# A change to a kernel

A Trainium2 kernel in raw Bass. Each change is traced through the code before it is run; then its result is given, and at the end why.

## The inputs

From the reference program:

~~~python
kernel_name = 'mk_conv_seq_d4_conv_nchw16_r4_045031'
~~~

The reference program's inputs, by name, type and shape:

~~~text
x: float32 [16, 16, 32, 32]
L0_conv_pn_g: float32 [1024]
L0_conv_pn_b: float32 [1024]
L0_conv_Wqk_p: float32 [1024, 2048]
L0_conv_Wv_p: float32 [1024, 1024]
L0_conv_conv_p_w: float32 [128, 1, 3, 3]
L0_conv_conv_p_b: float32 [128]
L0_conv_Wout_p: float32 [1024, 1024]
L0_conv_pln_g: float32 [1024]
L0_conv_pln_b: float32 [1024]
L0_conv_Wqk_w: float32 [1024, 2048]
L0_conv_wn_g: float32 [16384]
L0_conv_wn_b: float32 [16384]
L0_conv_Wv_w: float32 [16384, 1024]
L0_conv_conv_w_w: float32 [128, 1, 3, 3]
L0_conv_conv_w_b: float32 [128]
L0_conv_Wout_w: float32 [1024, 16384]
L1_conv_w1: float32 [16, 16, 3, 3]
L1_conv_b1: float32 [16]
L1_conv_w2: float32 [16, 16, 3, 3]
L1_conv_b2: float32 [16]
L2_conv_w1: float32 [16, 16, 3, 3]
L2_conv_b1: float32 [16]
L2_conv_w2: float32 [16, 16, 3, 3]
L2_conv_b2: float32 [16]
L3_conv_alpha_param: float32 []
L3_conv_beta_param: float32 []
~~~

## The kernel

This version passes the check below. Parts that the changes do not touch are left out, as marked.

~~~python
from contextlib import ExitStack
import concourse.bass as bass
from concourse import mybir
F32 = mybir.dt.float32
ALU = mybir.AluOpType
ACT = mybir.ActivationFunctionType
AX = mybir.AxisListType
P = 128
B, C, S = 16, 16, 32
HEADS = 8
PS = 8
PPW = S // PS
TOK = B * PPW * PPW
PD = PS * PS * C
WD = S * S * C
DH = PD // HEADS
KC = PD // P
TT = TOK // P
NBLK = TT * HEADS
BL = B // TT
G = 4
RG = S // G
WP = S + 2
ROWF = WP * B
ROW = S * B
NSLOT = 4
SLOTF = KC * 1024
PREFIX = ["q", "V0", "V1", "k", "V2", "V3", "V4", "v", "V5", "V6", "V7", "o", "wq", "wk"]
NV = WD // P // KC
NO = WD // 1024
V_FIRST = 8
STEPS = 10
NCH = 4
SLOTS = STEPS * NCH
LN_EPS, D_EPS, DT = 1e-5, 1e-6, 0.01
NCONV = 4
PARAMS = [("pn_g", KC), ("pn_b", KC), ("pln_g", KC), ("pln_b", KC), ("wn_g", P), ("wn_b", P),
# ... lines 38 to 41 left out
    COL[_n] = (_at, _at + _w)
    _at += _w
NPARAM = _at
MATS = ["SV", "DV", "SS", "-SS", "DS", "2DS", "DD", "2DD"]
def build(nc, x_patch, x_window, x_conv, params, wqk_p, wv_p, wout_p, wqk_w, wv_w, wout_w,
          conv_band, conv_halo, vmats, edge, y_rows, out):
    with ExitStack() as ctx:
        def sb(name, cols):
            return ctx.enter_context(nc.sbuf_tensor(name, [P, cols], F32))
        def sem(name):
            return ctx.enter_context(nc.semaphore(name))
        ring = sb("ring", NSLOT * SLOTF)
        prm = sb("prm", NPARAM)
        ones = sb("ones", P)
        xw = sb("xw", P * B + B)
        xa = sb("xa", G * ROWF)
        reg_a = sb("reg_a", 2048)
        reg_b = sb("reg_b", 2048)
        reg_c = sb("reg_c", 2048)
        reg_d = sb("reg_d", G * ROWF)
# ... lines 62 to 65 left out
        bank = ctx.enter_context(nc.psum_tensor("bank", [P, 8, 512], F32))
        def par(name):
            a, b = COL[name]
            return prm[:, a:b]
# ... lines 70 to 86 left out
        def sm(cols):
            at[0] += cols
            return small[:, at[0] - cols:at[0]]
# ... lines 90 to 97 left out
        dst = sm(TOK // 4)
# ... lines 99 to 102 left out
        ld_band, ld_vm = sem("ld_band"), sem("ld_vm")
# ... lines 104 to 106 left out
        ve = {n: sem("ve_" + n) for n in (
            "order", "consts", "patch_part", "patch_centred", "fl", "win_sums", "win_centred", "win_sq_sums", "xw", "pl_sums",
            "pl_sq_sums", "pln", "negmax", "prob", "pf", "dsl", "stage", "conv", "bank_turn", "img",
            "clip1", "clip2", "slope", "outer", "cross", "hn", "kh", "cliph", "diff", "clipd", "u", "pad", "fin", "u0")}
        ac = {n: sem("ac_" + n) for n in (
            "order", "patch_sq", "patch_std", "fl", "win_sq", "win_std", "pl_std", "qkv", "vt", "exp", "pt", "rows",
            "wwk", "wv", "conv", "evac1", "evac2", "sqr", "lnw", "psq", "w15", "lnd", "inv", "beta", "x3")}
        po = {n: sem("po_" + n) for n in ("zero", "stat", "bandz", "padz", "a", "t", "s", "cxy", "m", "absum", "nk")}
        halo_x, halo_y = sem("halo_x"), sem("halo_y")
        st_rows, ld_u, st_out = sem("st_rows"), [sem(f"ld_u{x}") for x in range(NCH)], sem("st_out")
        block = ctx.enter_context(nc.Block())
        stat = reg_e
        STATF = KC * B + B
        stat_v = [reg_e[:, 1024 + m * STATF:1024 + (m + 1) * STATF] for m in range(4)]
        CB = (RG + 2) * C
        bands = reg_c[:, 0:3 * NCONV * CB].rearrange("p (m n) -> p m n", n=CB)
        hmats = xw[:, 0:NCONV * P].rearrange("p (m n) -> p m n", n=P)
        halo_of = {0: reg_e[:, :].rearrange("p (g n) -> p g n", g=G), 1: reg_f[:, :].rearrange("p (g n) -> p g n", g=G)}
        la = [0]
        def arena(cols):
            la[0] += cols
            return ring[:, la[0] - cols:la[0]]
        u = arena(NCH * ROWF).rearrange("p (x w b) -> p x w b", x=NCH, b=B)
        x3 = arena(NCH * ROW).rearrange("p (x n) -> p x n", x=NCH)
        vm = arena(2 * len(MATS) * P).rearrange("p (m n) -> p m n", n=P)
        edge_m = arena(P)
        dual = lambda cols: [arena(cols) for _ in range(2)]
        h_t = dual(ROWF)
        h_a = [reg_d[:, n * ROWF:(n + 1) * ROWF] for n in range(4)]
        h_s = [xa[:, n * ROWF:(n + 1) * ROWF] for n in range(4)]
        fld = dual(5 * ROW)
        sqs = dual(3 * ROW)
        cxy, mxy, slope = dual(ROW), dual(ROW), dual(ROW)
        ab, abs_ = dual(2 * ROW), dual(ROW)
        num = dual(2 * ROW)
        lnw = [arena(ROW)] * 2
        den, inv = dual(2 * ROW), dual(2 * ROW)
        kh = num
        hb, dif = dual(ROW), dual(ROW)
        assert la[0] <= NSLOT * SLOTF
        def result(x):
            return kh[x // 2][:, (x % 2) * ROW:(x % 2 + 1) * ROW]
        def mat(name, first):
            return vm[:, MATS.index(name) + (0 if first else len(MATS)), :]
        def slot_ready(eng, k):
            eng.wait_ge(ld_slot[k % NSLOT], 16 * (k // NSLOT + 1))
        k0 = len(PREFIX)
        k1 = k0 + NV - V_FIRST
        U_PREFIX = V_FIRST + 2
        U_V = U_PREFIX + NV - V_FIRST
        U_ALL = U_V + NO
# ... lines 158 to 167 left out
        def _(sp):
            sp.dma_start(reg_a[:, :], x_patch).then_inc(ld_patch, 16)
            sp.dma_start(xw[:, 0:P * B], x_window).then_inc(ld_win, 16)
            vslot = 0
            for k, kind in enumerate(PREFIX + ["V"] * NSLOT):
                if k >= NSLOT:
                    sp.wait_ge(*released[k - NSLOT])
                if kind in ("q", "k"):
                    n0 = 0 if kind == "q" else PD
                    src = wqk_p.rearrange("(p k) n -> p k n", k=KC)[:, :, n0:n0 + PD]
                elif kind == "v":
                    src = wv_p.rearrange("(p k) n -> p k n", k=KC)
                elif kind == "o":
                    src = wout_p.rearrange("(h d) n -> d h n", d=DH)
                elif kind in ("wq", "wk"):
                    src = wqk_w[("wq", "wk").index(kind)].rearrange("p (k n) -> p k n", k=KC)
                else:
                    src = wv_w[vslot].rearrange("p (k n) -> p k n", k=KC)
                    vslot += 1
                sp.dma_start(slot[k % NSLOT], src).then_inc(ld_slot[k % NSLOT], 16)
            with sp.Fori(1, (NV - V_FIRST) // NSLOT) as i:
                for m in range(NSLOT):
                    sp.wait_ge(pe["slot_used"], i * NSLOT + (U_PREFIX + m - NSLOT + 1))
                    r = (k0 + m) % NSLOT
                    sp.dma_start(ring[:, r * SLOTF:(r + 1) * SLOTF], wv_w[i * NSLOT + (V_FIRST + m)]).then_inc(ld_slot[r], 16)
            with sp.Fori(0, NO // NSLOT) as i:
                for m in range(NSLOT):
                    sp.wait_ge(pe["slot_used"], i * NSLOT + (U_V + m - NSLOT + 1))
                    r = (k1 + m) % NSLOT
                    sp.dma_start(ring[:, r * SLOTF:(r + 1) * SLOTF], wout_w[i * NSLOT + m]).then_inc(ld_slot[r], 16)
            sp.wait_ge(pe["slot_used"], U_ALL)
            sp.dma_start(vm, vmats.rearrange("p (m n) -> p m n", n=P)).then_inc(ld_vm, 16)
            sp.dma_start(edge_m, edge).then_inc(ld_vm, 16)
            for layer in range(NCONV):
                src, halo, hs = (xa4, halo_of[0], halo_x) if layer % 2 == 0 else (xb4, halo_of[1], halo_y)
                if layer == 0:
                    sp.wait_ge(ve["stage"], NO)
                    sp.wait_ge(po["zero"], 4)
                elif layer % 2 == 0:
                    sp.wait_ge(ve["conv"], G * layer // 2)
                else:
                    sp.wait_ge(ac["conv"], G * (layer + 1) // 2)
                for dw in range(3):
                    sp.dma_start(halo[dw * C:(dw + 1) * C, 1:G, :],
                                 src[P - C:P, 0:G - 1, dw:dw + S, :].rearrange("p g w b -> p g (w b)")).then_inc(hs, 16)
                    sp.dma_start(halo[(3 + dw) * C:(4 + dw) * C, 0:G - 1, :],
                                 src[0:C, 1:G, dw:dw + S, :].rearrange("p g w b -> p g (w b)")).then_inc(hs, 16)
            for g in range(G):
                sp.wait_ge(ve["conv"], G * NCONV // 2 - G + g + 1)
                sp.dma_start(y_rows[:, g * RG:(g + 1) * RG, :].rearrange("c r n -> r c n"),
                             xa4[:, g, 1:S + 1, :].rearrange("p w b -> p (w b)")).then_inc(st_rows, 16)
            sp.wait_ge(st_rows, 16 * G)
            for x in range(NCH):
                sp.dma_start(x3[:, x, :], y_rows[x * 4:(x + 1) * 4].rearrange("c h n -> (c h) n")).then_inc(ld_u[x], 16)
            for x in range(NCH):
                sp.wait_ge(ve["fin"], x + 1)
                sp.dma_start(out[x * P:(x + 1) * P, :], result(x)).then_inc(st_out, 16)
            sp.wait_ge(st_out, 16 * NCH)
        @block.tensor
        def _(te):
            def used(ins):
                ins.then_inc(pe["slot_used"], 1)
            def all_sum(dst, src, ready, value, signal):
                te.wait_ge(ready, value)
                te.matmul(dst, ones[:, :], src, start=True, stop=True).then_inc(pe[signal], 1)
            def project_t(k, first):
                slot_ready(te, k)
                for h in range(HEADS):
# ... lines 236 to 246 left out
            def thin(k, lhs, b_, n0, start, stop):
                for c in range(KC):
                    for j in range(4):
                        ins = te.matmul(bank[32 * j:32 * j + 32, b_, n0:n0 + 256], lhs(c),
                                        slot[k % NSLOT][:, c, 256 * j:256 * j + 256],
                                        start=start and c == 0, stop=stop and c == KC - 1, skip_group_check=True)
                return ins
            def v_slot(s):
                k = PREFIX.index(f"V{s}")
                slot_ready(te, k)
                used(thin(k, lambda c: xw[:, (s * KC + c) * B:(s * KC + c) * B + 2 * B], 7, 0, s == 0, False))
# ... lines 258 to 350 left out
            for layer in range(NCONV):
                src, halo, hs = (xa4, halo_of[0], halo_x) if layer % 2 == 0 else (xb4, halo_of[1], halo_y)
                b0 = 4 * (layer % 2)
                for g in range(G):
                    if layer:
                        te.wait_ge(ve["conv"] if layer % 2 == 0 else ac["conv"],
                                   G * layer // 2 - G + g + 1 if layer % 2 == 0 else G * (layer // 2) + g + 1)
                    for dw in range(3):
# ... lines 359 to 361 left out
                for g in range(G):
                    te.matmul(bank[:, b0 + g, :], hmats[0:6 * C, layer, :], halo[0:6 * C, g, :],
                              start=False, stop=True).then_inc(pe["conv"], 1)
            def fields(k, c, first, wait):
                par_ = c % 2
                a3 = h_a[c].rearrange("p (w b) -> p w b", b=B)
                s3 = h_s[c].rearrange("p (w b) -> p w b", b=B)
                b1 = 5 * par_
                te.wait_ge(po["a"], k + 1)
                if wait:
                    te.wait_ge(ac["evac1"], k - 1)
                te.matmul(bank[:, b1, :], mat("SV", first), a3[:, 1:S + 1], start=True, stop=True)
                for n, (m, sh) in enumerate((("DS", 0), ("2DS", 1), ("DS", 2))):
                    te.matmul(bank[:, b1 + 2, :], mat(m, first), a3[:, sh:sh + S], start=(n == 0), stop=(n == 2))
                te.wait_ge(po["s"], k + 1)
                te.matmul(bank[:, b1 + 1, :], mat("DV", first), s3[:, 1:S + 1],
                          start=True, stop=True).then_inc(pe["fld1"], 1)
                if wait or c:
                    te.wait_ge(ac["evac2"], k)
                for n, (m, sh) in enumerate((("DD", 0), ("2DD", 1), ("DD", 2))):
                    te.matmul(bank[:, 3, :], mat(m, first), s3[:, sh:sh + S], start=(n == 0), stop=(n == 2))
                te.matmul(bank[:, 4, :], mat("SS", first), a3[:, 2:S + 2], start=True, stop=False)
                te.matmul(bank[:, 4, :], mat("-SS", first), a3[:, 0:S], start=False, stop=True).then_inc(pe["fld2"], 1)
            te.wait_ge(ld_vm, 32)
            te.wait_ge(ve["conv"], G * NCONV // 2)
            for k in range(4):
                fields(k, k, True, k >= 2)
            with te.Fori(1, STEPS) as i:
                for c in range(NCH):
                    fields(i * NCH + c, c, False, True)
            te.wait_ge(ac["evac2"], SLOTS)
            for x in range(NCH):
                te.wait_ge(ve["pad"], SLOTS - NCH + x + 1)
                te.matmul(bank[:, x, :], edge_m, u[:, x, 1:S + 1, :], start=True, stop=True).then_inc(pe["edge"], 1)
        @block.vector
        def _(v):
            n_order = [0]
            def then(ins):
                n_order[0] += 1
                ins.then_inc(ve["order"], 1)
                v.wait_ge(ve["order"], n_order[0])
            def kb(row, k):
                return row.unsqueeze(1).to_broadcast([P, k, row.shape[1]])
            then(v.memset(ones[:, :], 1.0))
# ... lines 406 to 562 left out
            for n in range(G * NCONV // 2):
                layer, g = 1 + 2 * (n // G), n % G
                v.wait_ge(pe["conv"], layer * G + g + 1)
                if n == 0:
                    v.wait_ge(ve["stage"], NO)
                    v.wait_ge(halo_x, 96)
                if n == G:
                    v.wait_ge(ve["conv"], G)
                    v.wait_ge(halo_x, 192)
                v.scalar_tensor_tensor(xa4[:, g, 1:S + 1, :], bank[:, 4 + g, :].rearrange("p (w b) -> p w b", b=B),
                                       par("conv_b")[:, layer:layer + 1], xa4[:, g, 1:S + 1, :],
                                       ALU.add, ALU.add).then_inc(ve["conv"], 1)
            def f(par_, n, m=1):
                return fld[par_][:, n * ROW:(n + m) * ROW]
            def slot_step(k, q, c, new, old):
                n, uc = 1 - q, u[:, c, 1:S + 1, :]
                if old:
                    v.wait_ge(po["nk"], k - 1)
                    v.wait_ge(ac["inv"], k - 1)
                    v.wait_ge(ve["hn"], k - 1)
                    v.tensor_tensor(kh[q], num[q], inv[q], ALU.mult).then_inc(ve["kh"], 1)
                if new:
                    v.wait_ge(ac["evac1"], k)
                    v.tensor_scalar(f(n, 0, 3), f(n, 0, 3), 10.0, -10.0, ALU.min, ALU.max).then_inc(ve["clip1"], 1)
                if old:
                    v.wait_ge(ve["kh"], k - 1)
                    v.tensor_scalar(kh[q], kh[q], 5.0, -5.0, ALU.min, ALU.max).then_inc(ve["cliph"], 1)
                if new:
                    v.wait_ge(ac["evac2"], k)
                    v.tensor_scalar(f(n, 3, 2), f(n, 3, 2), 10.0, -10.0, ALU.min, ALU.max).then_inc(ve["clip2"], 1)
                    v.wait_ge(ac["sqr"], k)
                    v.scalar_tensor_tensor(slope[n], sqs[n][:, 0:ROW], 1.0, sqs[n][:, ROW:2 * ROW],
                                           ALU.add, ALU.add).then_inc(ve["slope"], 1)
                    v.wait_ge(ve["clip2"], k)
                    v.scalar_tensor_tensor(ab[n], sqs[n][:, 0:2 * ROW], 1.0, f(n, 3, 2),
                                           ALU.add, ALU.mult).then_inc(ve["outer"], 1)
                if old:
                    v.wait_ge(ac["beta"], k - 1)
                    v.scalar_tensor_tensor(dif[q], kh[q][:, 0:ROW], par("alpha"), hb[q],
                                           ALU.mult, ALU.add).then_inc(ve["diff"], 1)
                if new:
                    v.wait_ge(po["cxy"], k)
                    v.scalar_tensor_tensor(cxy[n], cxy[n], -2.0, f(n, 2), ALU.mult, ALU.mult).then_inc(ve["cross"], 1)
                if old:
                    v.wait_ge(ve["diff"], k - 1)
                    v.tensor_scalar(dif[q], dif[q], 1.0, -1.0, ALU.min, ALU.max).then_inc(ve["clipd"], 1)
                if new:
                    v.wait_ge(ve["cross"], k)
                    v.wait_ge(po["absum"], k)
                    v.tensor_tensor(num[n][:, ROW:2 * ROW], abs_[n], cxy[n], ALU.add).then_inc(ve["hn"], 1)
                if old:
                    v.wait_ge(ve["clipd"], k - 1)
                    v.scalar_tensor_tensor(uc, dif[q].rearrange("p (w b) -> p w b", b=B), DT, uc,
                                           ALU.mult, ALU.add).then_inc(ve["u"], 1)
                    v.wait_ge(ve["u"], k - 1)
                    v.tensor_copy(u[:, c, 1:S + 1:S - 1, :], u[:, c, 2:S:S - 3, :]).then_inc(ve["pad"], 1)
            v.wait_ge(pe["slot_used"], U_ALL)
            v.wait_ge(po["padz"], 1)
            for n in ("alpha", "beta"):
                then(v.scalar_tensor_tensor(par(n), par(n), -1.0, par(n), ALU.mult, ALU.max))
            for x in range(NCH):
                v.wait_ge(ld_u[x], 16)
                v.tensor_copy(u[:, x, 1:S + 1, :], x3[:, x, :].rearrange("p (w b) -> p w b", b=B)).then_inc(ve["u0"], 1)
            slot_step(1, 1, 0, True, False)
            for k in range(2, 6):
                slot_step(k, k % 2, (k - 2) % NCH, True, True)
            with v.Fori(1, (SLOTS - 2) // NCH) as i:
                for m in range(NCH):
                    slot_step(i * NCH + (m + 2), m % 2, m, True, True)
            for k in range(NCH * ((SLOTS - 2) // NCH) + 2, SLOTS + 2):
                slot_step(k, k % 2, (k - 2) % NCH, k <= SLOTS, True)
            for x in range(NCH):
                v.wait_ge(pe["edge"], x + 1)
                v.wait_ge(ac["x3"], x + 1)
                if x == 0:
                    v.wait_ge(ve["diff"], SLOTS)
                v.scalar_tensor_tensor(result(x), bank[:, x, :], 0.7, x3[:, x, :], ALU.mult, ALU.add).then_inc(ve["fin"], 1)
        @block.scalar
        def _(a):
# ... lines 642 to 682 left out
            a.wait_ge(pe["slot_used"], U_PREFIX)
            a.activation(reg_b[:, 0:256], bank[:, 6, 256:512], ACT.Copy).then_inc(ac["wwk"], 1)
            a.wait_ge(ve["dsl"], 1)
            a.activation(wexp, logit, ACT.Exp).then_inc(ac["wwk"], 1)
            a.wait_ge(pe["slot_used"], U_V)
            a.wait_ge(ve["img"], TT)
            a.activation(reg_b[:, 0:256], bank[:, 7, 0:256], ACT.Copy).then_inc(ac["wv"], 1)
            for n in range(G * NCONV // 2):
                layer, g = 2 * (n // G), n % G
                a.wait_ge(pe["conv"], layer * G + g + 1)
                if n == 0:
                    a.wait_ge(po["zero"], 2)
                if n == G:
                    a.wait_ge(halo_y, 96)
                a.activation(xb4[:, g, 1:S + 1, :], bank[:, g, :].rearrange("p (w b) -> p w b", b=B), ACT.Relu,
                             bias=par("conv_b")[:, layer:layer + 1]).then_inc(ac["conv"], 1)
            def slot_step(k, q, new, old):
                n = 1 - q
                if new:
                    a.wait_ge(pe["fld1"], k)
                    a.activation(fld[n][:, 0:3 * ROW], bank[:, 5 * n:5 * n + 3, :].rearrange("p x n -> p (x n)"),
                                 ACT.Copy).then_inc(ac["evac1"], 1)
                    a.wait_ge(pe["fld2"], k)
                    a.activation(fld[n][:, 3 * ROW:5 * ROW], bank[:, 3:5, :].rearrange("p x n -> p (x n)"),
                                 ACT.Copy).then_inc(ac["evac2"], 1)
                    a.wait_ge(ve["clip1"], k)
                    a.activation(sqs[n], fld[n][:, 0:3 * ROW], ACT.Square).then_inc(ac["sqr"], 1)
                if old:
                    a.wait_ge(ve["cliph"], k - 1)
                    a.activation(hb[q], kh[q][:, ROW:2 * ROW], ACT.Copy, scale=par("beta")).then_inc(ac["beta"], 1)
                if not new:
                    return
                q = n
                a.wait_ge(ve["slope"], k)
                a.activation(lnw[q], slope[q], ACT.Ln, bias=d_eps).then_inc(ac["lnw"], 1)
                a.activation(den[q][:, 0:ROW], slope[q], ACT.Square).then_inc(ac["psq"], 1)
                a.wait_ge(ac["lnw"], k)
                a.activation(den[q][:, ROW:2 * ROW], lnw[q], ACT.Exp, bias=ln2, scale=1.5).then_inc(ac["w15"], 1)
                a.wait_ge(ac["psq"], k)
                a.wait_ge(ac["w15"], k)
                a.activation(den[q], den[q], ACT.Ln, bias=d_eps).then_inc(ac["lnd"], 1)
                a.wait_ge(ac["lnd"], k)
                a.activation(inv[q], den[q], ACT.Exp, scale=-1.0).then_inc(ac["inv"], 1)
            nc.scalar.preload_act_table_set("natural_log_exp_and_others")
            a.wait_ge(ve["u0"], NCH)
            for x in range(NCH):
                a.activation(x3[:, x, :], x3[:, x, :], ACT.Copy, scale=0.3).then_inc(ac["x3"], 1)
            slot_step(1, 1, True, False)
            for k in range(2, 6):
                slot_step(k, k % 2, True, True)
            with a.Fori(1, (SLOTS - 2) // NCH) as i:
                for m in range(NCH):
                    slot_step(i * NCH + (m + 2), m % 2, True, True)
            for k in range(NCH * ((SLOTS - 2) // NCH) + 2, SLOTS + 2):
                slot_step(k, k % 2, k <= SLOTS, True)
        @block.gpsimd
        def _(p):
            p.memset(xa[:, :], 0.0).then_inc(po["zero"], 1)
            p.wait_ge(pe["scores"], 4)
            p.memset(reg_d[:, :], 0.0).then_inc(po["zero"], 1)
            p.wait_ge(pe["attn"], 4)
            p.wait_ge(ve["xw"], 1)
            for m in range(NSLOT):
                n = V_FIRST + m
                p.tensor_copy(stat_v[m], xw[:, n * KC * B:n * KC * B + STATF]).then_inc(po["stat"], 1)
            with p.Fori(1, (NV - V_FIRST) // NSLOT) as i:
                for m in range(NSLOT):
                    p.wait_ge(pe["slot_used"], i * NSLOT + (U_PREFIX + m - NSLOT + 1))
                    p.tensor_copy(stat_v[m], xw[:, bass.ds(i * (NSLOT * KC * B) + (V_FIRST + m) * KC * B, STATF)])\
                        .then_inc(po["stat"], 1)
            p.wait_ge(ve["img"], TT)
            p.memset(bands, 0.0).then_inc(po["bandz"], 1)
            p.wait_ge(po["bandz"], 1)
            for r in range(RG):
                p.dma_start(bands[r * C:(r + 1) * C, :, r * C:(r + 3) * C],
                            conv_band.rearrange("c (m n) -> c m n", n=3 * C)).then_inc(ld_band, 16)
            p.wait_ge(pe["slot_used"], U_V)
            p.memset(hmats, 0.0).then_inc(po["bandz"], 1)
            p.wait_ge(po["bandz"], 2)
            halo_src = conv_halo.rearrange("c (s m n) -> c s m n", s=2, n=C)
            p.dma_start(hmats[0:3 * C, :, 0:C], halo_src[:, 0]).then_inc(ld_band, 16)
            p.dma_start(hmats[3 * C:6 * C, :, P - C:P], halo_src[:, 1]).then_inc(ld_band, 16)
            p.memset(reg_e[:, :], 0.0).then_inc(po["zero"], 1)
            p.wait_ge(ve["pf"], 4)
            p.memset(reg_f[:, :], 0.0).then_inc(po["zero"], 1)
            p.wait_ge(pe["slot_used"], U_ALL)
            p.memset(u, 0.0).then_inc(po["padz"], 1)
            p.wait_ge(st_rows, 16 * G)
            def horizontal(k, c, later):
                if not later:
                    p.wait_ge(ve["u0"], k + 1)
                else:
                    p.wait_ge(ve["pad"], k - (NCH - 1))
                    p.wait_ge(pe["fld2"], k - (NCH - 1))
                uc = u[:, c].rearrange("p w b -> p (w b)")
                p.tensor_tensor(h_a[c][:, B:(S + 1) * B], uc[:, 2 * B:], uc[:, 0:S * B], ALU.subtract).then_inc(po["a"], 1)
                p.tensor_tensor(h_t[c % 2][:, 0:(S + 1) * B], uc[:, 0:(S + 1) * B], uc[:, B:], ALU.add).then_inc(po["t"], 1)
                p.wait_ge(po["t"], k + 1)
                p.tensor_tensor(h_s[c][:, B:(S + 1) * B], h_t[c % 2][:, 0:S * B], h_t[c % 2][:, B:(S + 1) * B],
                                ALU.add).then_inc(po["s"], 1)
            def products(k, q):
                p.wait_ge(ve["clip1"], k)
                p.tensor_tensor(cxy[q], fld[q][:, 0:ROW], fld[q][:, ROW:2 * ROW], ALU.mult).then_inc(po["cxy"], 1)
                p.wait_ge(ve["clip2"], k)
                p.tensor_tensor(mxy[q], fld[q][:, 3 * ROW:4 * ROW], fld[q][:, 4 * ROW:5 * ROW], ALU.mult).then_inc(po["m"], 1)
                p.wait_ge(ve["outer"], k)
                p.tensor_tensor(abs_[q], ab[q][:, 0:ROW], ab[q][:, ROW:2 * ROW], ALU.add).then_inc(po["absum"], 1)
                p.wait_ge(po["m"], k)
                p.wait_ge(ac["sqr"], k)
                p.tensor_tensor(num[q][:, 0:ROW], mxy[q], sqs[q][:, 2 * ROW:3 * ROW], ALU.subtract).then_inc(po["nk"], 1)
            horizontal(0, 0, False)
            horizontal(1, 1, False)
            for k in range(1, 6):
                horizontal(k + 1, (k + 1) % NCH, k + 1 >= NCH)
                products(k, (k - 1) % 2)
            with p.Fori(1, (SLOTS - 2) // NCH) as i:
                for m in range(NCH):
                    k = i * NCH + (m + 2)
                    horizontal(k + 1, (m + 3) % NCH, True)
                    products(k, (m + 1) % 2)
            for k in range(NCH * ((SLOTS - 2) // NCH) + 2, SLOTS + 1):
                if k + 1 < SLOTS:
                    horizontal(k + 1, (k + 1) % NCH, True)
                products(k, (k - 1) % 2)
    return nc
def vertical_operators(np):
    sv = np.eye(S) * 2 + np.eye(S, k=1) + np.eye(S, k=-1)
    dv = np.eye(S, k=1) - np.eye(S, k=-1)
    edge = np.eye(S)
    edge[0], edge[S - 1] = edge[1], edge[S - 2]
    ops = {"SV": sv / 8, "DV": dv / 8, "SS": sv @ sv / 64, "-SS": -sv @ sv / 64, "DS": dv @ sv / 64,
           "2DS": 2 * dv @ sv / 64, "DD": dv @ dv / 64, "2DD": 2 * dv @ dv / 64}
    four = lambda m: np.kron(np.eye(P // S), m.T)
    mats = [four(ops[n]) for n in MATS] + [four(ops[n] @ edge) for n in MATS]
    return (np.concatenate(mats, 1).astype(np.float32), four(edge).astype(np.float32))
def kernel(**inputs):
    import numpy as np
    import concourse.bacc as bacc
    from concourse.bass_utils import run_bass_kernel_spmd
    a = {k: np.asarray(v) for k, v in inputs.items()}
    x = a["x"]
    d = {}
    x8 = x.reshape(TT, BL, C, PPW, PS, PPW, PS)
    d["x_patch"] = x8.transpose(4, 6, 2, 0, 5, 3, 1).reshape(P, KC * TOK)
    d["x_window"] = x.transpose(2, 3, 1, 0).reshape(P, P * B)
    d["x_conv"] = x.reshape(B, C, G, RG, S).transpose(3, 1, 2, 4, 0).reshape(P, G * ROW)
    L0 = {k[len("L0_conv_"):]: v for k, v in a.items() if k.startswith("L0_conv_")}
    d["wqk_p"], d["wv_p"], d["wout_p"] = L0["Wqk_p"], L0["Wv_p"], L0["Wout_p"]
    d["wqk_w"] = L0["Wqk_w"].reshape(32, 4, KC, 2, PD).transpose(3, 1, 0, 2, 4).reshape(2, P, SLOTF)
    d["wv_w"] = L0["Wv_w"].reshape(P, NV, SLOTF).transpose(1, 0, 2)
    d["wout_w"] = L0["Wout_w"].reshape(4, KC, 32, G, 4, 2, 4, 8, C).transpose(3, 6, 0, 2, 1, 4, 7, 5, 8)\
        .reshape(NO, P, SLOTF)
    by_quadrant = lambda t: np.broadcast_to(t.reshape(1, 4, 32).transpose(0, 2, 1)[:, :, None, :], (4, 32, 2, 4)).reshape(P, KC)
    conv_w = np.stack([a[f"L{l}_conv_w{i}"] for l in (1, 2) for i in (1, 2)])
    conv_b = np.stack([a[f"L{l}_conv_b{i}"] for l in (1, 2) for i in (1, 2)])
    d["conv_band"] = conv_w[:, :, :, ::-1, :].transpose(2, 0, 4, 3, 1).reshape(C, 3 * NCONV * 3 * C)
    d["conv_halo"] = conv_w[:, :, :, 0::2, :].transpose(4, 2, 3, 0, 1).reshape(3 * C, 2 * NCONV * C)
    tok = np.arange(P)
    rows = tok // 4
    pooled_at = np.arange(P) % 32
    cols = {
        "pn_g": L0["pn_g"].reshape(P, KC), "pn_b": L0["pn_b"].reshape(P, KC),
        "pln_g": L0["pln_g"].reshape(32, 4, KC).transpose(1, 0, 2).reshape(P, KC),
        "pln_b": L0["pln_b"].reshape(32, 4, KC).transpose(1, 0, 2).reshape(P, KC),
        "wn_g": L0["wn_g"].reshape(P, P), "wn_b": L0["wn_b"].reshape(P, P),
        "cp_w": L0["conv_p_w"].reshape(DH, 9), "cp_b": L0["conv_p_b"].reshape(DH, 1),
        "cw_w": by_quadrant(L0["conv_w_w"][:, 0, 1, 1]), "cw_b": by_quadrant(L0["conv_w_b"]),
        "conv_b": np.tile(conv_b.T, (RG, 1)),
        "alpha": np.broadcast_to(a["L3_conv_alpha_param"].reshape(1, 1), (P, 1)),
        "beta": np.broadcast_to(a["L3_conv_beta_param"].reshape(1, 1), (P, 1)),
        "ident": np.eye(P, dtype=np.float32),
        "mask": np.where(tok[:, None] % BL == tok[None] % BL, 0.0, -1e30).astype(np.float32),
        "pool": (((rows // 4)[:, None] * 4 + (tok % 4)[:, None]) == pooled_at[None]).astype(np.float32) / 16,
    }
    d["params"] = np.concatenate([cols[n] for n, _ in PARAMS], 1)
    d["vmats"], d["edge"] = vertical_operators(np)
    nc = bacc.Bacc("TRN2", target_bir_lowering=False, num_devices=1)
    arrays, args = {}, []
    for n in ("x_patch", "x_window", "x_conv", "params", "wqk_p", "wv_p", "wout_p", "wqk_w", "wv_w", "wout_w",
              "conv_band", "conv_halo", "vmats", "edge"):
        arrays[n] = np.ascontiguousarray(d[n])
        assert arrays[n].dtype == np.float32, n
        args.append(nc.dram_tensor(n, arrays[n].shape, F32, kind="ExternalInput").ap())
    args.append(nc.dram_tensor("y_rows", (C, S, ROW), F32, kind="Internal").ap())
    args.append(nc.dram_tensor("out", (NCH * P, ROW), F32, kind="ExternalOutput").ap())
    build(nc, *args)
    r = run_bass_kernel_spmd(nc, [arrays], core_ids=[0])
    return r.results[0]["out"].reshape(C, S, S, B).transpose(3, 0, 1, 2)
~~~

## The check

Each version is built for the chip and then run in the instruction-level simulator with its race detector on. The run must end, and the outputs must be finite and agree with the reference within bounds. A version can fail by a data race, a semaphore race, a deadlock, NaN or inf, wrong values, a read of memory that it has not written, or a refusal by the build. The simulator fills memory that was never written with NaN and refuses most reads of bytes that still belong to an earlier tile.

## Change 1, to the kernel above

~~~diff
--- before.py
+++ after.py
@@ -2,6 +2,7 @@
 import concourse.bass as bass
 from concourse import mybir
 F32 = mybir.dt.float32
+FR = mybir.dt.float32r
 ALU = mybir.AluOpType
 ACT = mybir.ActivationFunctionType
 AX = mybir.AxisListType
@@ -42,7 +43,14 @@
     COL[_n] = (_at, _at + _w)
     _at += _w
 NPARAM = _at
-MATS = ["SV", "DV", "SS", "-SS", "DS", "2DS", "DD", "2DD"]
+UX = ((1, "SV"), (-1, "-SV"))
+UY = ((0, "2DV"), (1, "DV"), (-1, "DV"))
+UXY = ((2, "DS"), (1, "2DS"), (-1, "-2DS"), (-2, "-DS"))
+UYY = ((0, "6DD"), (1, "4DD"), (-1, "4DD"), (2, "DD"), (-2, "DD"))
+UXX = ((0, "-2SS"), (2, "SS"), (-2, "SS"))
+MATS = ["SV", "-SV", "DV", "2DV", "SS", "-2SS", "DS", "2DS", "-2DS", "-DS", "DD", "4DD", "6DD", "-DD"]
+PW = S + 4
+PROW = PW * B
 def build(nc, x_patch, x_window, x_conv, params, wqk_p, wv_p, wout_p, wqk_w, wv_w, wout_w,
           conv_band, conv_halo, vmats, edge, y_rows, out):
     with ExitStack() as ctx:
@@ -107,11 +115,11 @@
         ve = {n: sem("ve_" + n) for n in (
             "order", "consts", "patch_part", "patch_centred", "fl", "win_sums", "win_centred", "win_sq_sums", "xw", "pl_sums",
             "pl_sq_sums", "pln", "negmax", "prob", "pf", "dsl", "stage", "conv", "bank_turn", "img",
-            "clip1", "clip2", "slope", "outer", "cross", "hn", "kh", "cliph", "diff", "clipd", "u", "pad", "fin", "u0")}
+            "clip1", "clip2", "slope", "outer", "cross", "kh", "cliph", "diff", "clipd", "u", "pad", "fin")}
         ac = {n: sem("ac_" + n) for n in (
             "order", "patch_sq", "patch_std", "fl", "win_sq", "win_std", "pl_std", "qkv", "vt", "exp", "pt", "rows",
-            "wwk", "wv", "conv", "evac1", "evac2", "sqr", "lnw", "psq", "w15", "lnd", "inv", "beta", "x3")}
-        po = {n: sem("po_" + n) for n in ("zero", "stat", "bandz", "padz", "a", "t", "s", "cxy", "m", "absum", "nk")}
+            "wwk", "wv", "conv", "evac1", "sqr", "lnw", "psq", "w15", "lnd", "inv", "beta", "x3", "hi", "vm")}
+        po = {n: sem("po_" + n) for n in ("zero", "stat", "bandz", "padz", "lo", "cxy", "m", "absum", "hn", "nk")}
         halo_x, halo_y = sem("halo_x"), sem("halo_y")
         st_rows, ld_u, st_out = sem("st_rows"), [sem(f"ld_u{x}") for x in range(NCH)], sem("st_out")
         block = ctx.enter_context(nc.Block())
@@ -126,14 +134,17 @@
         def arena(cols):
             la[0] += cols
             return ring[:, la[0] - cols:la[0]]
-        u = arena(NCH * ROWF).rearrange("p (x w b) -> p x w b", x=NCH, b=B)
-        x3 = arena(NCH * ROW).rearrange("p (x n) -> p x n", x=NCH)
-        vm = arena(2 * len(MATS) * P).rearrange("p (m n) -> p m n", n=P)
+        u = arena(NCH * ROW).rearrange("p (x w b) -> p x w b", x=NCH, b=B)
+        x3 = reg_a[:, :].rearrange("p (x n) -> p x n", x=NCH)
+        NVM = 2 * len(MATS) * P
+        vmr = arena(NVM).bitcast(FR)
         edge_m = arena(P)
         dual = lambda cols: [arena(cols) for _ in range(2)]
-        h_t = dual(ROWF)
-        h_a = [reg_d[:, n * ROWF:(n + 1) * ROWF] for n in range(4)]
-        h_s = [xa[:, n * ROWF:(n + 1) * ROWF] for n in range(4)]
+        parts = arena(2 * NCH * PROW)
+        u_hi = [parts[:, c * PROW:(c + 1) * PROW].bitcast(FR) for c in range(NCH)]
+        u_lo = [parts[:, (NCH + c) * PROW:(NCH + c + 1) * PROW].bitcast(FR) for c in range(NCH)]
+        inner = lambda t: t[:, 2 * B:(S + 2) * B]
+        vm = ring[:, la[0]:la[0] + NVM]
         fld = dual(5 * ROW)
         sqs = dual(3 * ROW)
         cxy, mxy, slope = dual(ROW), dual(ROW), dual(ROW)
@@ -142,12 +153,13 @@
         lnw = [arena(ROW)] * 2
         den, inv = dual(2 * ROW), dual(2 * ROW)
         kh = num
-        hb, dif = dual(ROW), dual(ROW)
+        hb, dif = ([reg_b[:, n * ROW:(n + 1) * ROW] for n in ns] for ns in ((0, 1), (2, 3)))
         assert la[0] <= NSLOT * SLOTF
         def result(x):
             return kh[x // 2][:, (x % 2) * ROW:(x % 2 + 1) * ROW]
         def mat(name, first):
-            return vm[:, MATS.index(name) + (0 if first else len(MATS)), :]
+            n = MATS.index(name) + (0 if first else len(MATS))
+            return vmr[:, n * P:(n + 1) * P]
         def slot_ready(eng, k):
             eng.wait_ge(ld_slot[k % NSLOT], 16 * (k // NSLOT + 1))
         k0 = len(PREFIX)
@@ -196,7 +208,7 @@
                     r = (k1 + m) % NSLOT
                     sp.dma_start(ring[:, r * SLOTF:(r + 1) * SLOTF], wout_w[i * NSLOT + m]).then_inc(ld_slot[r], 16)
             sp.wait_ge(pe["slot_used"], U_ALL)
-            sp.dma_start(vm, vmats.rearrange("p (m n) -> p m n", n=P)).then_inc(ld_vm, 16)
+            sp.dma_start(vm, vmats).then_inc(ld_vm, 16)
             sp.dma_start(edge_m, edge).then_inc(ld_vm, 16)
             for layer in range(NCONV):
                 src, halo, hs = (xa4, halo_of[0], halo_x) if layer % 2 == 0 else (xb4, halo_of[1], halo_y)
@@ -218,7 +230,8 @@
                              xa4[:, g, 1:S + 1, :].rearrange("p w b -> p (w b)")).then_inc(st_rows, 16)
             sp.wait_ge(st_rows, 16 * G)
             for x in range(NCH):
-                sp.dma_start(x3[:, x, :], y_rows[x * 4:(x + 1) * 4].rearrange("c h n -> (c h) n")).then_inc(ld_u[x], 16)
+                sp.dma_start(u[:, x].rearrange("p w b -> p (w b)"),
+                             y_rows[x * 4:(x + 1) * 4].rearrange("c h n -> (c h) n")).then_inc(ld_u[x], 16)
             for x in range(NCH):
                 sp.wait_ge(ve["fin"], x + 1)
                 sp.dma_start(out[x * P:(x + 1) * P, :], result(x)).then_inc(st_out, 16)
@@ -362,26 +375,33 @@
                 for g in range(G):
                     te.matmul(bank[:, b0 + g, :], hmats[0:6 * C, layer, :], halo[0:6 * C, g, :],
                               start=False, stop=True).then_inc(pe["conv"], 1)
+            def stencil(dst, c, first, terms, ends):
+                last = None
+                for part in (u_hi[c], u_lo[c]):
+                    p3 = part[:, :].rearrange("p (w b) -> p w b", b=B)
+                    for n, (off, m) in enumerate(terms):
+                        last = te.matmul(dst, mat(m, first), p3[:, 2 + off:2 + off + S, :],
+                                         start=(part is u_hi[c] and n == 0),
+                                         stop=(part is u_lo[c] and n == len(terms) - 1 and not ends))
+                    for n, (a_, b_, step, m) in enumerate(ends):
+                        last = te.matmul(dst.rearrange("p (w b) -> p w b", b=B)[:, a_:b_:step, :], mat(m, first),
+                                         p3[:, 2 + a_:2 + b_:step, :], start=False,
+                                         stop=(part is u_lo[c] and n == len(ends) - 1))
+                return last
             def fields(k, c, first, wait):
-                par_ = c % 2
-                a3 = h_a[c].rearrange("p (w b) -> p w b", b=B)
-                s3 = h_s[c].rearrange("p (w b) -> p w b", b=B)
-                b1 = 5 * par_
-                te.wait_ge(po["a"], k + 1)
+                b1 = 5 * (c % 2)
+                te.wait_ge(po["lo"], k + 1)
                 if wait:
                     te.wait_ge(ac["evac1"], k - 1)
-                te.matmul(bank[:, b1, :], mat("SV", first), a3[:, 1:S + 1], start=True, stop=True)
-                for n, (m, sh) in enumerate((("DS", 0), ("2DS", 1), ("DS", 2))):
-                    te.matmul(bank[:, b1 + 2, :], mat(m, first), a3[:, sh:sh + S], start=(n == 0), stop=(n == 2))
-                te.wait_ge(po["s"], k + 1)
-                te.matmul(bank[:, b1 + 1, :], mat("DV", first), s3[:, 1:S + 1],
-                          start=True, stop=True).then_inc(pe["fld1"], 1)
+                stencil(bank[:, b1, :], c, first, UX, ())
+                stencil(bank[:, b1 + 1, :], c, first, UY, ())
+                stencil(bank[:, b1 + 2, :], c, first, UXY,
+                        ((0, 1, 1, "-DS"), (S - 1, S, 1, "DS"))).then_inc(pe["fld1"], 1)
                 if wait or c:
-                    te.wait_ge(ac["evac2"], k)
-                for n, (m, sh) in enumerate((("DD", 0), ("2DD", 1), ("DD", 2))):
-                    te.matmul(bank[:, 3, :], mat(m, first), s3[:, sh:sh + S], start=(n == 0), stop=(n == 2))
-                te.matmul(bank[:, 4, :], mat("SS", first), a3[:, 2:S + 2], start=True, stop=False)
-                te.matmul(bank[:, 4, :], mat("-SS", first), a3[:, 0:S], start=False, stop=True).then_inc(pe["fld2"], 1)
+                    te.wait_ge(ve["clip2"], k)
+                stencil(bank[:, 3, :], c, first, UYY, ((0, S, S - 1, "-DD"),))
+                stencil(bank[:, 4, :], c, first, UXX, ((0, S, S - 1, "SS"),)).then_inc(pe["fld2"], 1)
+            te.wait_ge(ac["vm"], 1)
             te.wait_ge(ld_vm, 32)
             te.wait_ge(ve["conv"], G * NCONV // 2)
             for k in range(4):
@@ -389,10 +409,10 @@
             with te.Fori(1, STEPS) as i:
                 for c in range(NCH):
                     fields(i * NCH + c, c, False, True)
-            te.wait_ge(ac["evac2"], SLOTS)
+            te.wait_ge(ve["clip2"], SLOTS)
             for x in range(NCH):
                 te.wait_ge(ve["pad"], SLOTS - NCH + x + 1)
-                te.matmul(bank[:, x, :], edge_m, u[:, x, 1:S + 1, :], start=True, stop=True).then_inc(pe["edge"], 1)
+                te.matmul(bank[:, x, :], edge_m, u[:, x], start=True, stop=True).then_inc(pe["edge"], 1)
         @block.vector
         def _(v):
             n_order = [0]
@@ -575,11 +595,11 @@
             def f(par_, n, m=1):
                 return fld[par_][:, n * ROW:(n + m) * ROW]
             def slot_step(k, q, c, new, old):
-                n, uc = 1 - q, u[:, c, 1:S + 1, :]
+                n, uc = 1 - q, u[:, c]
                 if old:
                     v.wait_ge(po["nk"], k - 1)
                     v.wait_ge(ac["inv"], k - 1)
-                    v.wait_ge(ve["hn"], k - 1)
+                    v.wait_ge(po["hn"], k - 1)
                     v.tensor_tensor(kh[q], num[q], inv[q], ALU.mult).then_inc(ve["kh"], 1)
                 if new:
                     v.wait_ge(ac["evac1"], k)
@@ -588,8 +608,9 @@
                     v.wait_ge(ve["kh"], k - 1)
                     v.tensor_scalar(kh[q], kh[q], 5.0, -5.0, ALU.min, ALU.max).then_inc(ve["cliph"], 1)
                 if new:
-                    v.wait_ge(ac["evac2"], k)
-                    v.tensor_scalar(f(n, 3, 2), f(n, 3, 2), 10.0, -10.0, ALU.min, ALU.max).then_inc(ve["clip2"], 1)
+                    v.wait_ge(pe["fld2"], k)
+                    v.tensor_scalar(f(n, 3, 2), bank[:, 3:5, :].rearrange("p x n -> p (x n)"), 10.0, -10.0,
+                                    ALU.min, ALU.max).then_inc(ve["clip2"], 1)
                     v.wait_ge(ac["sqr"], k)
                     v.scalar_tensor_tensor(slope[n], sqs[n][:, 0:ROW], 1.0, sqs[n][:, ROW:2 * ROW],
                                            ALU.add, ALU.add).then_inc(ve["slope"], 1)
@@ -606,26 +627,19 @@
                 if old:
                     v.wait_ge(ve["diff"], k - 1)
                     v.tensor_scalar(dif[q], dif[q], 1.0, -1.0, ALU.min, ALU.max).then_inc(ve["clipd"], 1)
-                if new:
-                    v.wait_ge(ve["cross"], k)
-                    v.wait_ge(po["absum"], k)
-                    v.tensor_tensor(num[n][:, ROW:2 * ROW], abs_[n], cxy[n], ALU.add).then_inc(ve["hn"], 1)
                 if old:
                     v.wait_ge(ve["clipd"], k - 1)
+                    if old == "first":
+                        v.wait_ge(ac["x3"], k - 1)
                     v.scalar_tensor_tensor(uc, dif[q].rearrange("p (w b) -> p w b", b=B), DT, uc,
                                            ALU.mult, ALU.add).then_inc(ve["u"], 1)
                     v.wait_ge(ve["u"], k - 1)
-                    v.tensor_copy(u[:, c, 1:S + 1:S - 1, :], u[:, c, 2:S:S - 3, :]).then_inc(ve["pad"], 1)
-            v.wait_ge(pe["slot_used"], U_ALL)
-            v.wait_ge(po["padz"], 1)
+                    v.tensor_copy(u[:, c, 0:S:S - 1, :], u[:, c, 1:S - 1:S - 3, :]).then_inc(ve["pad"], 1)
             for n in ("alpha", "beta"):
                 then(v.scalar_tensor_tensor(par(n), par(n), -1.0, par(n), ALU.mult, ALU.max))
-            for x in range(NCH):
-                v.wait_ge(ld_u[x], 16)
-                v.tensor_copy(u[:, x, 1:S + 1, :], x3[:, x, :].rearrange("p (w b) -> p w b", b=B)).then_inc(ve["u0"], 1)
             slot_step(1, 1, 0, True, False)
             for k in range(2, 6):
-                slot_step(k, k % 2, (k - 2) % NCH, True, True)
+                slot_step(k, k % 2, (k - 2) % NCH, True, "first")
             with v.Fori(1, (SLOTS - 2) // NCH) as i:
                 for m in range(NCH):
                     slot_step(i * NCH + (m + 2), m % 2, m, True, True)
@@ -696,15 +710,22 @@
                     a.wait_ge(halo_y, 96)
                 a.activation(xb4[:, g, 1:S + 1, :], bank[:, g, :].rearrange("p (w b) -> p w b", b=B), ACT.Relu,
                              bias=par("conv_b")[:, layer:layer + 1]).then_inc(ac["conv"], 1)
-            def slot_step(k, q, new, old):
+            def high(k, c, later):
+                if not later:
+                    a.wait_ge(ld_u[c], 16)
+                    a.wait_ge(po["padz"], 1)
+                else:
+                    a.wait_ge(ve["pad"], k - (NCH - 1))
+                    a.wait_ge(pe["fld2"], k - (NCH - 1))
+                a.activation(inner(u_hi[c]), u[:, c].rearrange("p w b -> p (w b)"), ACT.Copy).then_inc(ac["hi"], 1)
+            def slot_step(k, q, new, old, ahead):
                 n = 1 - q
+                if ahead is not None:
+                    high(k + 1, ahead, k + 1 >= NCH)
                 if new:
                     a.wait_ge(pe["fld1"], k)
                     a.activation(fld[n][:, 0:3 * ROW], bank[:, 5 * n:5 * n + 3, :].rearrange("p x n -> p (x n)"),
                                  ACT.Copy).then_inc(ac["evac1"], 1)
-                    a.wait_ge(pe["fld2"], k)
-                    a.activation(fld[n][:, 3 * ROW:5 * ROW], bank[:, 3:5, :].rearrange("p x n -> p (x n)"),
-                                 ACT.Copy).then_inc(ac["evac2"], 1)
                     a.wait_ge(ve["clip1"], k)
                     a.activation(sqs[n], fld[n][:, 0:3 * ROW], ACT.Square).then_inc(ac["sqr"], 1)
                 if old:
@@ -724,17 +745,21 @@
                 a.wait_ge(ac["lnd"], k)
                 a.activation(inv[q], den[q], ACT.Exp, scale=-1.0).then_inc(ac["inv"], 1)
             nc.scalar.preload_act_table_set("natural_log_exp_and_others")
-            a.wait_ge(ve["u0"], NCH)
+            a.wait_ge(ld_vm, 32)
+            a.activation(vmr[:, :], vm, ACT.Copy).then_inc(ac["vm"], 1)
+            high(0, 0, False)
+            high(1, 1, False)
             for x in range(NCH):
-                a.activation(x3[:, x, :], x3[:, x, :], ACT.Copy, scale=0.3).then_inc(ac["x3"], 1)
-            slot_step(1, 1, True, False)
+                a.wait_ge(ld_u[x], 16)
+                a.activation(x3[:, x, :], u[:, x].rearrange("p w b -> p (w b)"), ACT.Copy, scale=0.3).then_inc(ac["x3"], 1)
+            slot_step(1, 1, True, False, 2)
             for k in range(2, 6):
-                slot_step(k, k % 2, True, True)
+                slot_step(k, k % 2, True, True, (k + 1) % NCH)
             with a.Fori(1, (SLOTS - 2) // NCH) as i:
                 for m in range(NCH):
-                    slot_step(i * NCH + (m + 2), m % 2, True, True)
+                    slot_step(i * NCH + (m + 2), m % 2, True, True, (m + 3) % NCH)
             for k in range(NCH * ((SLOTS - 2) // NCH) + 2, SLOTS + 2):
-                slot_step(k, k % 2, k <= SLOTS, True)
+                slot_step(k, k % 2, k <= SLOTS, True, (k + 1) % NCH if k + 1 < SLOTS else None)
         @block.gpsimd
         def _(p):
             p.memset(xa[:, :], 0.0).then_inc(po["zero"], 1)
@@ -766,20 +791,11 @@
             p.wait_ge(ve["pf"], 4)
             p.memset(reg_f[:, :], 0.0).then_inc(po["zero"], 1)
             p.wait_ge(pe["slot_used"], U_ALL)
-            p.memset(u, 0.0).then_inc(po["padz"], 1)
-            p.wait_ge(st_rows, 16 * G)
-            def horizontal(k, c, later):
-                if not later:
-                    p.wait_ge(ve["u0"], k + 1)
-                else:
-                    p.wait_ge(ve["pad"], k - (NCH - 1))
-                    p.wait_ge(pe["fld2"], k - (NCH - 1))
-                uc = u[:, c].rearrange("p w b -> p (w b)")
-                p.tensor_tensor(h_a[c][:, B:(S + 1) * B], uc[:, 2 * B:], uc[:, 0:S * B], ALU.subtract).then_inc(po["a"], 1)
-                p.tensor_tensor(h_t[c % 2][:, 0:(S + 1) * B], uc[:, 0:(S + 1) * B], uc[:, B:], ALU.add).then_inc(po["t"], 1)
-                p.wait_ge(po["t"], k + 1)
-                p.tensor_tensor(h_s[c][:, B:(S + 1) * B], h_t[c % 2][:, 0:S * B], h_t[c % 2][:, B:(S + 1) * B],
-                                ALU.add).then_inc(po["s"], 1)
+            p.memset(parts.bitcast(FR), 0.0).then_inc(po["padz"], 1)
+            def low(k, c):
+                p.wait_ge(ac["hi"], k + 1)
+                p.tensor_tensor(inner(u_lo[c]), u[:, c].rearrange("p w b -> p (w b)"),
+                                inner(u_hi[c]).bitcast(F32), ALU.subtract).then_inc(po["lo"], 1)
             def products(k, q):
                 p.wait_ge(ve["clip1"], k)
                 p.tensor_tensor(cxy[q], fld[q][:, 0:ROW], fld[q][:, ROW:2 * ROW], ALU.mult).then_inc(po["cxy"], 1)
@@ -787,22 +803,25 @@
                 p.tensor_tensor(mxy[q], fld[q][:, 3 * ROW:4 * ROW], fld[q][:, 4 * ROW:5 * ROW], ALU.mult).then_inc(po["m"], 1)
                 p.wait_ge(ve["outer"], k)
                 p.tensor_tensor(abs_[q], ab[q][:, 0:ROW], ab[q][:, ROW:2 * ROW], ALU.add).then_inc(po["absum"], 1)
+                p.wait_ge(ve["cross"], k)
+                p.wait_ge(po["absum"], k)
+                p.tensor_tensor(num[q][:, ROW:2 * ROW], abs_[q], cxy[q], ALU.add).then_inc(po["hn"], 1)
                 p.wait_ge(po["m"], k)
                 p.wait_ge(ac["sqr"], k)
                 p.tensor_tensor(num[q][:, 0:ROW], mxy[q], sqs[q][:, 2 * ROW:3 * ROW], ALU.subtract).then_inc(po["nk"], 1)
-            horizontal(0, 0, False)
-            horizontal(1, 1, False)
+            low(0, 0)
+            low(1, 1)
             for k in range(1, 6):
-                horizontal(k + 1, (k + 1) % NCH, k + 1 >= NCH)
+                low(k + 1, (k + 1) % NCH)
                 products(k, (k - 1) % 2)
             with p.Fori(1, (SLOTS - 2) // NCH) as i:
                 for m in range(NCH):
                     k = i * NCH + (m + 2)
-                    horizontal(k + 1, (m + 3) % NCH, True)
+                    low(k + 1, (m + 3) % NCH)
                     products(k, (m + 1) % 2)
             for k in range(NCH * ((SLOTS - 2) // NCH) + 2, SLOTS + 1):
                 if k + 1 < SLOTS:
-                    horizontal(k + 1, (k + 1) % NCH, True)
+                    low(k + 1, (k + 1) % NCH)
                 products(k, (k - 1) % 2)
     return nc
 def vertical_operators(np):
@@ -810,10 +829,12 @@
     dv = np.eye(S, k=1) - np.eye(S, k=-1)
     edge = np.eye(S)
     edge[0], edge[S - 1] = edge[1], edge[S - 2]
-    ops = {"SV": sv / 8, "DV": dv / 8, "SS": sv @ sv / 64, "-SS": -sv @ sv / 64, "DS": dv @ sv / 64,
-           "2DS": 2 * dv @ sv / 64, "DD": dv @ dv / 64, "2DD": 2 * dv @ dv / 64}
+    ops = {"SV": sv / 8, "DV": dv / 8, "SS": sv @ sv / 64, "DS": dv @ sv / 64, "DD": dv @ dv / 64}
+    def op(name):
+        factor = name[:-2]
+        return {"": 1, "-": -1}.get(factor) or int(factor), ops[name[-2:]]
     four = lambda m: np.kron(np.eye(P // S), m.T)
-    mats = [four(ops[n]) for n in MATS] + [four(ops[n] @ edge) for n in MATS]
+    mats = [four(op(n)[0] * op(n)[1]) for n in MATS] + [four(op(n)[0] * op(n)[1] @ edge) for n in MATS]
     return (np.concatenate(mats, 1).astype(np.float32), four(edge).astype(np.float32))
 def kernel(**inputs):
     import numpy as np
~~~

### Trace

1. Hunks in order.
 - `FR` is added. `MATS` grows from 8 to 14 names, with term tables `UX`..`UXX`, `PW`=36 and `PROW`=576.
 - Semaphores `hn`, `u0`, `evac2`, `a`, `t`, `s` go. `hi`, `vm`, `lo` and `po["hn"]` come.
 - The arena is relaid: `u` unpadded, `vmr`, `parts`, and `vm` laid over what follows. `x3` moves to reg_a, `hb` and `dif` to reg_b.
 - SP loads `u` directly. TensorE runs `stencil` over banks 0-7. VectorE clips straight from banks 3-4.
 - ScalarE makes `u_hi`. GpSimd makes `u_lo` and takes over the `num` upper half. The host builds the new matrices.

2. Space. KC=8, so the ring has 32768 columns. `u` is 0..2048, `vmr` (2·14·128=3584) ends at 5632, `edge_m` at 5760, `parts` (4608) at 10368. Then fld reaches 15488, sqs 18560, the cxy trio 21632, ab and abs_ 24704, num 26752, lnw 27264, den and inv 31360. The assert holds.

3. `vm = ring[:, la[0]:la[0] + NVM]` covers 10368..13952, which is fld[0] and part of fld[1]. Can a field write hit it before it is copied? `a.activation(vmr[:, :], vm, ACT.Copy)` is its only reader. The first evacuation waits `pe["fld1"]`, and TensorE waits `ac["vm"]` first. VectorE's first write there waits `pe["fld2"]` or `evac1`. Closed. The loads into `vm` and `edge_m` follow `slot_used >= U_ALL`.

4. First writers. `u` is filled by SP after `st_rows`, all 512 columns per chunk, with no pad left to fill. `parts` is zeroed by `p.memset(parts.bitcast(FR), 0.0)`, then `high` waits `ld_u` and `padz`. `low` waits `hi`, and TensorE waits `lo`, so pad columns 0, 1, 34 and 35 are written before any read.

5. Reg_a and reg_b. `x3` is written after `ld_u`, hence after `ve["conv"]` reached 8. `hb` and `dif` start later still. The printed users of reg_b end with the window stage; some earlier uses of both lie in left-out lines. Nothing printed conflicts.

6. Stencil algebra. Formerly a[w]=u[w+1]-u[w-1], zero outside 0..31.
 - `UX` gives SV times that. `UY` gives DV on (1,2,1).
 - `UXY`: a[w-1]+2a[w]+a[w+1] expands to offsets +2, +1, -1, -2 with weights 1, 2, -2, -1. At w=0 the expansion wrongly admits a[-1]=u0, so -DS is due; at w=31 it admits -u31, so +DS is due. Both match `ends`.
 - `UYY` expands to 1,4,6,4,1 and the end rows lose u0 or u31: `-DD`. `UXX` needs +SS at both ends. All match.
 - `p3[:, 2:34:31]` selects 2 and 33, the data ends. Every needed name is in `MATS`, and `op` parses "", "-", "2", "-2", "4", "6".

7. Accumulation. `start` is set only on the first u_hi term, which covers all 512 columns. By the Trainium skill's PSUM page, a flagless matmul adds where the written bit is set, so the rest accumulate. In `UXY`, `UYY` and `UXX` the stop falls on a partial column set. Could that harm? The same page says stop behaves as no flag. Whether the builder objects to a partial close is not shown.

8. Banks. Slot j writes banks 0-2 or 5-7 plus 3-4. `fields(k)` waits `evac1 >= k-1` (same parity, two slots back) and `clip2 >= k` (previous slot's read of 3-4). ScalarE reads 5n..5n+2 while VectorE reads 3-4: disjoint banks. Closing edges: `clip2 >= 40` comes after VectorE waited `evac1 >= 40`, so banks 0-3 are free.

9. Reuse of `u_hi`, `u_lo`. Slot 4 (chunk 0) waits `pad >= 1` and `fld2 >= 1`: chunk 0 has been updated and slot 0's matmuls have ended. Slot 39 waits 36 and 36. `low` inherits both through `hi`. The update of `u` for 1-based slot j descends from `fld1 >= j`, which descends from `lo >= j`, so both readers are done. The `x3` copy also reads `u`; `if old == "first": v.wait_ge(ac["x3"], k - 1)` covers chunks 0..3 at k=2..5.

10. `hn` on GpSimd writes `num[q][:, ROW:]`, which is `kh`, read by ScalarE's beta copy two slots before. `p.wait_ge(ve["cross"], k)` follows VectorE's wait `beta >= k-1`. Closed. `absum` is waited before the read of `abs_`. Overwrites of `cxy`, `ab` and `abs_` at slot k follow VectorE's `po["hn"] >= k-1`. `kh` waits `po["hn"]` and `nk`.

11. Overwrites of fld. VectorE now writes fields 3-4 at slot k after `nk >= k-1`, so `m(k-2)` is done. ScalarE's `evac1(39)` has no `high` before it, but step 38 waited `cliph >= 37`, which follows `nk >= 37` and `cross(37)`. Closed.

12. Deadlock by hand. ScalarE step k begins with `high(k+1)`, needing pad k-2 from VectorE step k-1. That needs `sqr(k-1)`, `inv(k-2)`, `beta(k-2)`, all from ScalarE up to step k-1, and `cxy(k-1)` from GpSimd. `products(k-1)` sits behind `low(k)`, which needs `high(k)` from ScalarE step k-1. No cycle. k=1: `high(2)` waits only `ld_u` and `padz`. k=38: ahead is 39%4=3. k=39..41: none. `hi` totals 2+38=40, as do the `low` calls.

13. Loop ranges: (40-2)//4=9, the loop runs k=6..37, the tail 38..41. In the loop, `high(k + 1, ahead, k + 1 >= NCH)` compares a loop expression with 4. Does that choose `later`? Elsewhere in the loop a literal `True` is passed. Comparisons such as `rv < n` exist as condition objects; a truthy object gives the right branch, while a raising test would stop the build. The printed code does not settle it.

14. Operand types. Both matmul operands are FR, written by ScalarE copies, the GpSimd subtraction and the memset under that type. The matrices are small dyadic values. `u_hi` plus `u_lo` restores `u` to nearly full precision, whether or not the write rounds. GpSimd touches no PSUM, and the VectorE clip has one PSUM input. The edge matmul stays F32 on both sides.

15. Weighing. No ordering, bank or algebra fault was found. The riskiest new access is GpSimd's write of `num` over `kh`, closed by `p.wait_ge(ve["cross"], k)`. What remains is builder acceptance of the symbolic comparison in step 13, then the partial stop. The forecast is a pass, with a build refusal as the alternative.

Verdict before the run: it passes the check (chance of passing: 68 in 100).

### Result

The version was refused by the build.

~~~text
AssertionError: memset: ap has dtype dt.float32r, which MEMSET cannot write (the compiler back end fails NEFF generation with NCC_IXCG864, an ISA check); memset a float32 bitcast of the access pattern instead, ap.bitcast(dt.float32), which fills it with the constant's float32 bits (a float32r matmul truncates the low 12 mantissa bits of whatever the tile holds)
  line 889, in kernel: build(nc, *args)
  line 763, in build: @block.gpsimd
  line 794, in _: p.memset(parts.bitcast(FR), 0.0).then_inc(po["padz"], 1)
~~~

## Trying a fix

The message refuses the memset at line 794 because its output has dtype float32r, which MEMSET cannot write. `arena` returns a slice of `ring`, an F32 tensor, so `parts` is already float32. Change 1 wrote `p.memset(parts.bitcast(FR), 0.0)`, and that bitcast alone gives the output the refused type. The replaced `p.memset(u, 0.0)` had none. A repair can still zero all 4608 columns, pads included, before `padz` rises, but under float32. A float32 zero is all zero bits, so a matmul that truncates 12 low mantissa bits still reads zero. Dropping the bitcast at the memset suffices; `u_hi` and `u_lo` keep their FR views for the copies, subtractions and matmuls. No other printed memset has an FR output.

~~~diff
--- before.py
+++ after.py
@@ -792,5 +792,5 @@
             p.memset(reg_f[:, :], 0.0).then_inc(po["zero"], 1)
             p.wait_ge(pe["slot_used"], U_ALL)
-            p.memset(parts.bitcast(FR), 0.0).then_inc(po["padz"], 1)
+            p.memset(parts, 0.0).then_inc(po["padz"], 1)
             def low(k, c):
                 p.wait_ge(ac["hi"], k + 1)
~~~

The memset now writes float32 zeros over the same bytes, with the same semaphore and order, so this refusal goes. The traceback stops in the GpSimd block, after the tensor and scalar blocks were traced, so the loop comparison and the partial stop raised nothing there. Remaining risks are a later build check on float32r operands that a float32 memset filled, and lost precision if ScalarE's FR copy leaves all bits in `u_hi`. A pass is more likely. Chance of passing: 77 in 100.

The patched version was refused by the build.

~~~text
DOES NOT COMPILE: [INTERNAL_ERROR] [NCC_INLA001] Unhandled exception with message: === BIR verification failed ===
Reason: Instruction output is consumed by FP32r matmult I-1253 but is not rounded to FP32r
Instruction: I-54
Opcode: DMACopy
Instruction Source: (DMACopy: I-54)Source Kernel "kernel:"File "kernel.py",line 199
Output index: 0
Argument AP:
Access Pattern: [[32768,128],[1024,8],[1,1024]]
Offset: 0
Memory Location: {ring}@SB<0,16512>(128x131072)#Internal DebugInfo: <ring||[128, 32768]>
~~~

### A second try, on top of the first

The memset refusal is gone, and a fault that it hid now shows. The verifier wants the output shown, consumed by an FP32r matmul, rounded to FP32r. Its example, I-54, is the line 199 DMA that fills [8][1024] columns of `ring` from offset 0. `vmr`, at 2048 to 5632, and `parts` are views of the same tensor, so the weight loads count as unrounded writers although ScalarE and GpSimd overwrite the bytes later. All of `ring` receives such loads, the 8192 float32r columns likely fit nowhere else, and by the Trainium skill's DMA page an SP load cannot cast to float32r. A repair needs operands without that demand. Bfloat16 halves keep the high and low split and the stencils; matrix entries, small integers over 8 or 64, stay exact.

~~~diff
--- before.py
+++ after.py
@@ -3,5 +3,5 @@
 from concourse import mybir
 F32 = mybir.dt.float32
-FR = mybir.dt.float32r
+BF = mybir.dt.bfloat16
 ALU = mybir.AluOpType
 ACT = mybir.ActivationFunctionType
@@ -138,10 +138,10 @@
         x3 = reg_a[:, :].rearrange("p (x n) -> p x n", x=NCH)
         NVM = 2 * len(MATS) * P
-        vmr = arena(NVM).bitcast(FR)
+        vmr = arena(NVM // 2).bitcast(BF)
         edge_m = arena(P)
         dual = lambda cols: [arena(cols) for _ in range(2)]
-        parts = arena(2 * NCH * PROW)
-        u_hi = [parts[:, c * PROW:(c + 1) * PROW].bitcast(FR) for c in range(NCH)]
-        u_lo = [parts[:, (NCH + c) * PROW:(NCH + c + 1) * PROW].bitcast(FR) for c in range(NCH)]
+        parts = arena(NCH * PROW).bitcast(BF)
+        u_hi = [parts[:, c * PROW:(c + 1) * PROW] for c in range(NCH)]
+        u_lo = [parts[:, (NCH + c) * PROW:(NCH + c + 1) * PROW] for c in range(NCH)]
         inner = lambda t: t[:, 2 * B:(S + 2) * B]
         vm = ring[:, la[0]:la[0] + NVM]
@@ -796,5 +796,5 @@
                 p.wait_ge(ac["hi"], k + 1)
                 p.tensor_tensor(inner(u_lo[c]), u[:, c].rearrange("p w b -> p (w b)"),
-                                inner(u_hi[c]).bitcast(F32), ALU.subtract).then_inc(po["lo"], 1)
+                                inner(u_hi[c]), ALU.subtract).then_inc(po["lo"], 1)
             def products(k, q):
                 p.wait_ge(ve["clip1"], k)
~~~

No matmul reads float32r any more, so the verifier's demand falls away. The arena shrinks by 4096 columns, `vm` becomes 6272 to 9856, still inside the two `fld` buffers, and no wait changes. Two bfloat16 parts carry about 16 bits of `u`; each step adds at most DT times a value clipped to 1, so the bounds should hold. The main risk is whether `bitcast` accepts a narrower element. Chance of passing: 72 in 100.

The patched version passed the check.

The run confirms that the build accepts the patched version and that its outputs stay within the bounds; it was not run on a chip. The patch cures both refusals for the check and adds no wait. It gives up float32r: two bfloat16 parts keep about 16 bits of `u`, where the change aimed at nearly all. That the float32r columns fit nowhere else was a guess at left-out allocations, so the second try's "A repair needs operands without that demand" was not shown. The narrower `bitcast` worked.

## Why change 1 failed

Two rules decide the case. By the first message, a memset may not write float32r, whatever the value. By the second, an output that a float32r matmul consumes and that is not rounded to float32r can make the build refuse, as the DMA load's did here.

The second rule was applied here to an early load of weights. That load writes plain float32 into a slot of `ring`, and `vmr` and `parts` are views of the same tensor. ScalarE, and for the low parts GpSimd, write the stencil data long after the load, and TensorE waits for them. That order is sound for the data, but it did not save the build. An order of events answers a race; it does not answer a check that ties matmul operands to the writers of their tensor.

Before the change every printed matmul operand and memset was F32, so neither rule applied. In the patched version the memset writes bfloat16 and the stencil matmuls read bfloat16, which again leaves both rules without an object.

On a chip. The build refuses this version, so no program exists and nothing reaches a chip.

The trace in hindsight. Step 14 went wrong. It lists "the memset under that type" among the writers of FR data and accepts it, as though a type fit for a ScalarE copy were fit for a memset too. Step 4 had quoted the same line and asked only whether bytes are written before they are read. Step 14 also looked at the late writers alone. Step 2 had placed `vmr` and `parts` inside the ring, and the weight loads of SP write those columns as F32, so the types of all writers had to be compared.

Its "whether or not the write rounds" is unsound for a float32r matmul. By the first message such a matmul truncates the low 12 mantissa bits, so an unrounded copy would leave `u_lo` at zero and lose those bits of `u`. In the patched version the copy writes bfloat16, so the low part is what that narrowing leaves over.

Step 15 expected a refusal as the alternative, but for other causes. The comparison `k + 1 >= NCH` in the loop (step 13) and the stop on a partial column set (step 7) are unchanged in the patched version, which passed. The arena sums of step 2 and the `hi` and `low` counts of step 12 recount correctly.

To carry over. When a change retypes a buffer to float32r for matmul, check every instruction that writes the new view against its own allowed output types: a memset may not write float32r, even to store zero. Then check every other writer of the tensor that the view is taken from. An earlier plain float32 load into the same tensor can make the build refuse the matmul, even where rounded data replaces it before the read.
